# A change to a kernel

A Trainium2 kernel in Tile. Each change is traced through the code before it is run; then its result is given, and at the end why.

## The inputs

From the reference program:

~~~python
kernel_name = 'mk_macaron_d1_jaxref_r4_d3e0fe'
_drawn_inputs = setup_inputs
def setup_inputs(seed: int=0):
    np.random.seed(seed)
    _w = jnp.asarray
    def _L0_attn_setup():
        import jax, jax.numpy as jnp
        import numpy as np
        B_SZ, T, D_IN, H = (8, 256, 256, 256)
        key = jax.random.key(seed)
        ks = jax.random.split(key, 9)
        lim_u = 1.0 / np.sqrt(D_IN)
        return {'x': jax.random.normal(ks[0], (B_SZ, T, D_IN), dtype=jnp.float32), 'W_u': jax.random.uniform(ks[1], (H, D_IN), jnp.float32, -lim_u, lim_u), 'b_u': jax.random.uniform(ks[2], (H,), jnp.float32, -lim_u, lim_u), 'W_g': jax.random.uniform(ks[3], (H, D_IN), jnp.float32, -lim_u, lim_u), 'b_g': jax.random.uniform(ks[4], (H,), jnp.float32, -lim_u, lim_u), 'A': jnp.eye(H, dtype=jnp.float32) * 0.6, 'Bm': jax.random.normal(ks[5], (H, H), dtype=jnp.float32), 'Cm': jax.random.normal(ks[6], (H, H), dtype=jnp.float32), 'D': jax.random.normal(ks[7], (H,), dtype=jnp.float32)}
    _L0_attn_in = _L0_attn_setup()
    def _L0_ffn_setup():
        import math
        import jax, jax.numpy as jnp
        from jax import lax
        import numpy as np
        E = 16
        K = 2
        CF = 1.25
        key = jax.random.key(seed)
        k0, k1, k2, k3, k4 = jax.random.split(key, 5)
        B, S, D, H = (2, 512, 256, 256)
        scale = 0.02
        return {'x': jax.random.normal(k0, (B, S, D), dtype=jnp.float32), 'router_w': jax.random.normal(k1, (D, E), dtype=jnp.float32) * scale, 'gate_w': jax.random.normal(k2, (E, D, H), dtype=jnp.float32) * scale, 'up_w': jax.random.normal(k3, (E, D, H), dtype=jnp.float32) * scale, 'down_w': jax.random.normal(k4, (E, H, D), dtype=jnp.float32) * scale}
    _L0_ffn_in = _L0_ffn_setup()
    _d = {'L0_attn_x': _L0_attn_in['x'], 'L0_attn_W_u': _L0_attn_in['W_u'], 'L0_attn_b_u': _L0_attn_in['b_u'], 'L0_attn_W_g': _L0_attn_in['W_g'], 'L0_attn_b_g': _L0_attn_in['b_g'], 'L0_attn_A': _L0_attn_in['A'], 'L0_attn_Bm': _L0_attn_in['Bm'], 'L0_attn_Cm': _L0_attn_in['Cm'], 'L0_attn_D': _L0_attn_in['D'], 'L0_ffn_router_w': _L0_ffn_in['router_w'], 'L0_ffn_gate_w': _L0_ffn_in['gate_w'], 'L0_ffn_up_w': _L0_ffn_in['up_w'], 'L0_ffn_down_w': _L0_ffn_in['down_w']}
    _x0 = _d['L0_attn_x']
    _d['L0_attn_x'] = jax.random.normal(jax.random.fold_in(jax.random.key(seed), 1), (4, 2048, 256), dtype=_x0.dtype)
    del _x0
    return _d
def setup_inputs(seed=0):
    import zlib
    import numpy as np
    out = dict(_drawn_inputs(seed))
    spreads = {}
    factors = {'L0_attn_b_g': 3.414,
     'L0_attn_D': 3.651,
     'L0_ffn_router_w': 8.0,
     'L0_ffn_gate_w': 8.0,
     'L0_ffn_up_w': 8.0,
     'L0_ffn_down_w': 8.0}
    for name, (base, spread) in spreads.items():
        noise = np.random.default_rng([zlib.crc32(name.encode()), seed]).standard_normal(out[name].shape)
        drawn = base * np.exp(spread * noise) if base else spread * noise
        out[name] = jnp.asarray(drawn.astype(out[name].dtype))
    for name, factor in factors.items():
        out[name] = (out[name] * factor).astype(out[name].dtype)
    return out
~~~

## The kernel

This version passes the check below. Parts that the changes do not touch are left out, as marked.

~~~python
from contextlib import ExitStack, nullcontext
import concourse.bass as bass
import concourse.tile as tile
from concourse import mybir
from concourse._compat import with_exitstack
from concourse.masks import make_identity, make_upper_triangular
F32 = mybir.dt.float32
I32 = mybir.dt.int32
AF = mybir.ActivationFunctionType
ALU = mybir.AluOpType
AX = mybir.AxisListType
PSUM = bass.MemoryType.PSUM
DRAM = bass.MemoryType.DRAM
P = 128
D = 256
KC = D // P
# ... lines 17 to 31 stand in the diff
C_TOK, C_EXP, C_W = D, D + 1, D + 3
# ... lines 33 to 39 stand in the diff
    return ap.unsqueeze(1).to_broadcast([ap.shape[0], n, *ap.shape[1:]])
def weave(a, all_a, b, all_b):
    ta = tb = 0.0
    while a is not None or b is not None:
        if b is None or (a is not None and ta * all_b <= tb * all_a):
            step = next(a, None)
            if step is None:
                a = None
            else:
                ta += step
        else:
            step = next(b, None)
            if step is None:
                b = None
            else:
                tb += step
        yield
def run(steps):
    for _ in steps:
        pass
def spread(half, steps):
# ... lines 61 to 69 stand in the diff
            ins,
            a.name,
            mybir.DependencyInfo(mybir.DependencyClass.Sync, mybir.DependencyReason.DATA),
            reason="rows in common",
        )
    tc.declare_no_dep(ins, group=group, keep=list(after), reason="no rows in common")
    tc.add_to_no_dep_group(group, ins)
@with_exitstack
def macaron_kernel(ctx: ExitStack, tc: tile.TileContext, t: dict, out: bass.AP):
    nc = tc.nc
    const = ctx.enter_context(tc.tile_pool(name="const", bufs=1))
    dram = ctx.enter_context(tc.tile_pool(name="dram", bufs=1, space=DRAM))
# ... lines 82 to 89 stand in the diff
    make_identity(nc, ident)
    before = const.tile([P, P], F32, name="before")
    make_upper_triangular(nc, before, val=1.0, diag=False)
    ones = const.tile([P, P], F32, name="ones")
    nc.vector.memset(ones, 1.0)
    rev = const.tile([P, E], F32, name="rev")
    padio = const.tile([P, E], F32, name="padio")
    blk = const.tile([P, NB + 1], F32, name="blk")
    spare = const.tile([P, 1], F32, name="spare")
# ... lines 99 to 112 stand in the diff
            nc.vector.tensor_copy(dst, i)
        up = cp.tile([P, E], F32, name="up")
        nc.vector.tensor_scalar(up, rev, -1.0, float(E), ALU.mult, ALU.add)
        nc.vector.tensor_tensor(tri, over_first(up, E), over_last(up, E), ALU.is_le)
    pad = const.tile([P, ROW], F32, name="pad")
    nc.vector.memset(pad, 0.0)
    nc.vector.memset(pad[:, C_EXP : C_EXP + K], -1.0)
    nc.vector.tensor_copy(pad[:, C_TOK : C_TOK + 1], spare)
    rw = const.tile([P, KC, 32], F32, name="rw")
    nc.vector.memset(rw, 0.0)
    nc.scalar.dma_start(rw[:, :, :E], t["router_w"].rearrange("(k p) e -> p k e", p=P))
    def load_experts(pool):
        w_gu = pool.tile([P, E, KC, 2, D], F32, name="w_gu")
        w_dn = pool.tile([P, E, KC, D], F32, name="w_dn")
        for e in range(0, E, 4):
            s = slice(e, e + 4)
            for n, w in enumerate(("gate_w", "up_w")):
# ... lines 130 to 138 left out
    def tile_stats(pool, mv, s, x):
        st = pool.tile([P, nc.vector.BN_STATS_DIM], F32, name="st", bufs=2)
        nc.vector.bn_stats(st, x)
        nc.vector.bn_aggr(mv[:, s, :], st)
    def norm_scale(pool, mv):
        n = mv.shape[1]
        ve = pool.tile([P, n], F32, name="ve")
        nc.vector.tensor_scalar_add(ve, mv[:, :, 1], EPS)
        r = pool.tile([P, n], F32, name="r")
        ri = r.bitcast(I32)
        nc.vector.tensor_single_scalar(ri, ve.bitcast(I32), 1, ALU.logical_shift_right)
        nc.vector.tensor_scalar(ri, ri, -1.0, float(0x5F3759DF), ALU.mult, ALU.add)
        for i in range(3):
            q = pool.tile([P, n], F32, name="q")
            nc.vector.scalar_tensor_tensor(q, r, -0.5, r, ALU.mult, ALU.mult)
            nc.vector.tensor_tensor(q, q, ve, ALU.mult)
            rn = pool.tile([P, n], F32, name=f"rn{i}")
            nc.vector.scalar_tensor_tensor(rn, q, 1.5, r, ALU.add, ALU.mult)
            r = rn
            yield 0.6
        return r
# ... lines 160 to 170 stand in the diff
            self.one = self.whole.enter_context(tc.tile_pool(name=f"fone{f}", bufs=1))
            self.fe = self.one.tile([P, NB + 1], F32, name="fe")
            self.fr = self.one.tile([P, NB + 1], F32, name="fr")
            nc.vector.memset(self.fe, 0.0)
            nc.vector.memset(self.fr, 0.0)
            self.full = self.one.tile([P, E], F32, name="full0")
            nc.vector.memset(self.full, 0.0)
            self.past = self.one.tile([P, K * E], F32, name="past0")
            nc.vector.memset(self.past, 0.0)
            self.n = None
            self.b = 0
            self.loads, self.maps = [], []
            self.xes, self.xts, self.wts, self.hs, self.hts, self.es = {}, {}, {}, {}, {}, {}
            self.scatter(dummy, pad, 0)
        def open_front(self, rows, ps_t, ps_l):
            enter, f = self.front.enter_context, self.f
            self.sm = enter(tc.tile_pool(name=f"fsm{f}", bufs=1))
# ... lines 188 to 193 stand in the diff
                out_offset=bass.IndirectOffsetOnAxis(ap=idx, axis=0),
                in_=src,
                in_offset=None,
            ).ins
            only_after(tc, f"rows{self.f}", i, [])
            self.scatters[g].append(i)
        def scatter_next(self, upto=None):
            while self.waiting and (upto is None or self.waiting[0][2] <= upto):
                self.scatter(*self.waiting.pop(0))
# ... lines 203 to 219 stand in the diff
                        nc.vector.memset(xn[:, :, C_W + K :], 0.0)
# ... lines 221 to 227 stand in the diff
                                xn[:, :, C_TOK], tok[:, g, q * QT : (q + 1) * QT]
# ... lines 229 to 235 stand in the diff
                    for k in range(KC):
                        nc.tensor.transpose(
                            pt[:, k, :], rows[q][:, i, k * P : (k + 1) * P], ident
# ... lines 239 to 245 stand in the diff
                            nc.tensor.matmul(
                                lt[32 * c : 32 * (c + 1), 0, :],
                                lhsT=rw[:, k, :],
                                rhs=xts[q][:, k, c, :],
                                start=k == 0,
                                stop=k == KC - 1,
# ... lines 252 to 299 stand in the diff
                if b % 2:
                    yield 0.4
            own = sm.tile([P, K * E], F32, name="own")
# ... lines 303 to 309 stand in the diff
            nc.vector.scalar_tensor_tensor(pk, pk, 0.5, over_last(rs, K), ALU.mult, ALU.mult)
            pr = self.ps_t.tile([P, KC, P], F32, name="pt").rearrange("p k c -> p (k c)")
            base, tot = pr[:, : K * E], pr[:, P : P + K * E]
            nc.tensor.matmul(base, lhsT=before, rhs=own, start=True, stop=False)
            nc.tensor.matmul(base, lhsT=ones, rhs=self.past, start=False, stop=True)
            nc.tensor.matmul(tot, lhsT=ones, rhs=past, start=True, stop=True)
            self.past = past
            cnt = sm.tile([P, 2, K, E], F32, name="cnt")
            cntf = cnt.rearrange("p n k e -> p n (k e)")
            nc.scalar.copy(cntf[:, 0], base)
            nc.scalar.copy(cntf[:, 1], tot)
# ... lines 321 to 352 stand in the diff
                for i in range(QT):
                    for k in range(K):
                        j = q * QT + i
                        self.waiting.append((row[:, j, k : k + 1], rows[q][:, i, :], g))
                self.scatter_next()
                yield 0.4
            n = sm.tile([P, E], F32, name="n", bufs=2)
            nc.vector.tensor_tensor(n, cnt[:, 1, 0, :], cnt[:, 1, 1, :], ALU.add)
            self.n = n
            ni = sm.tile([P, E], I32, name="ni")
            nc.vector.tensor_copy(ni, n)
            nc.vector.tensor_single_scalar(ni, ni, 7, ALU.logical_shift_right)
            full = sm.tile([P, E], F32, name="full", bufs=3)
            nc.vector.tensor_copy(full, ni)
            new = sm.tile([P, E], F32, name="new", bufs=2)
            nc.vector.tensor_tensor(new, full, self.full, ALU.subtract)
# ... lines 369 to 385 stand in the diff
            nc.vector.tensor_reduce(base, old, AX.X, ALU.add)
            tr = sm.tile([P, E, E], F32, name="tr")
            nc.vector.tensor_tensor(tr, tri, over_first(new, E), ALU.mult)
            yield 0.6
            end = sm.tile([P, E], F32, name="end")
            nc.vector.tensor_reduce(end, tr, AX.X, ALU.add)
            nc.vector.tensor_scalar(end, end, base[:, 0:1], None, ALU.add)
            yield 0.7
            q = sm.tile([P, E], F32, name="qb")
            nc.vector.tensor_tensor(q, old, new, ALU.add)
            nc.vector.tensor_tensor(q, q, end, ALU.subtract)
            dq = sm.tile([P, E], F32, name="dq")
            nc.vector.memset(dq[:, E - 1 : E], 0.0)
            nc.vector.tensor_tensor(dq[:, : E - 1], q[:, 1:], q[:, : E - 1], ALU.subtract)
            yield 0.6
            le = sm.tile([P, w, E], F32, name="le")
            nc.vector.tensor_tensor(le, over_first(end, w), over_last(bs, E), ALU.is_le)
            yield 0.7
            eb = sm.tile([P, w], F32, name="eb")
            nc.vector.tensor_reduce(eb, le, AX.X, ALU.add)
            yield 0.7
            nc.vector.tensor_tensor(le, le, over_first(dq, w), ALU.mult)
            yield 0.7
            mb = sm.tile([P, w], F32, name="mb")
            nc.vector.tensor_reduce(mb, le, AX.X, ALU.add)
            yield 0.7
            nc.vector.scalar_tensor_tensor(mb, mb, q[:, 0:1], bs, ALU.add, ALU.add)
            row = sm.tile([P, w], F32, name="rowb")
            nc.vector.tensor_scalar_mul(row, eb, float(REGION))
            nc.vector.scalar_tensor_tensor(row, mb, float(P), row, ALU.mult, ALU.add)
            yield 0.7
            ok = sm.tile([P, w], F32, name="ok")
            nc.vector.tensor_scalar(ok, bs, base[:, 0:1], None, ALU.is_ge)
            nc.vector.scalar_tensor_tensor(
                ok, eb, float(E) - 0.5, ok, ALU.is_lt, ALU.mult
            )
            yield 0.4
            for dst, src in ((self.fe, eb), (self.fr, row)):
# ... lines 424 to 430 stand in the diff
                )
                nc.vector.tensor_tensor(
                    self.fr[:, lo:hi], self.fr[:, lo:hi], none, ALU.add
                )
        def end_groups(self):
            sm = self.sm
# ... lines 437 to 449 stand in the diff
        def open_experts(self, w_gu, w_dn, alone):
            enter = self.back.enter_context
            f = self.f
            self.w_gu, self.w_dn = w_gu, w_dn
            self.xep = enter(tc.tile_pool(name=f"exe{f}", bufs=6))
            self.wp = enter(tc.tile_pool(name=f"ew{f}", bufs=2))
# ... lines 456 to 462 stand in the diff
            nc.vector.tensor_copy(emap, self.fe[0:1, lo:hi])
            nc.vector.tensor_copy(rmap, self.fr[0:1, lo:hi])
            nc.vector.tensor_copy(eb, self.fe[:, lo:hi])
            for i in range(hi - lo):
# ... lines 467 to 473 stand in the diff
            xe = self.xep.tile([P, ROW], F32, name="xe")
            load = nc.sync.dma_start(xe, self.x_disp[bass.ds(row, P), :]).ins
            only_after(tc, f"rows{self.f}", load, sum(self.scatters[: g + 1], []))
            loads.append(load)
            self.xes[b] = xe
        def turn_block(self, b):
            xe = self.xes[b]
            pt = self.ps_1.tile([P, KC, P], F32, name="bt")
            for k in range(KC):
                nc.tensor.transpose(pt[:, k, :], xe[:, k * P : (k + 1) * P], ident)
            xt = self.wp.tile([P, KC, P], F32, name="xt")
            nc.scalar.copy(xt, pt)
            self.xts[b] = xt
        def weigh_block(self, b):
            xe, wp = self.xes.pop(b), self.wp
            _, _, eb, g = self.maps[b]
            wk = wp.tile([P, K], F32, name="wk")
            w = wp.tile([P, 1], F32, name="w", bufs=8)
            nc.vector.scalar_tensor_tensor(
                wk,
                xe[:, C_EXP : C_EXP + K],
                eb,
                xe[:, C_W : C_W + K],
                ALU.is_equal,
                ALU.mult,
# ... lines 499 to 505 stand in the diff
                nc.vector.tensor_tensor(off, off, at, ALU.add)
                at = off
            to = wp.tile([P, 1], I32, name="to", bufs=8)
            nc.vector.scalar_tensor_tensor(
                to, xe[:, C_EXP + 1 : C_EXP + 2], eb, at, ALU.is_equal, ALU.add
            )
            self.wts[b] = w, to
        def blocks(self, upto):
            wp, ahead = self.wp, AHEAD
            if self.b == 0:
                for b in range(ahead):
                    self.load_block(b)
                self.turn_block(0)
                self.weigh_block(0)
            last = NB + 2 if upto == NB else upto
            while self.b < last:
                i = self.b
                self.b += 1
                if i + ahead < NB:
                    self.load_block(i + ahead)
                if i < NB:
# ... lines 527 to 539 left out
                self.scatter_next()
                yield 1.75
                if 1 <= i <= NB:
                    pht = self.ps_1.tile([P, KC, P], F32, name="pht")
                    for k in range(KC):
                        nc.tensor.transpose(
                            pht[:, k, :], self.hs[i - 1][:, k * P : (k + 1) * P], ident
# ... lines 547 to 549 left out
                    nc.scalar.copy(ht, pht)
                    self.hts[i - 1] = ht
                if i < NB:
                    h = wp.tile([P, D], F32, name="h")
                    nc.vector.tensor_tensor(h, hg, gu[:, 1, :], ALU.mult)
                    self.hs[i] = h
                if i + 1 < NB:
                    self.turn_block(i + 1)
                self.scatter_next()
                yield 0.45
                if i >= 2:
# ... lines 561 to 582 left out
                    self.puts.append(put)
                if i < NB:
                    self.es[i] = e
                if i + 1 < NB:
                    self.weigh_block(i + 1)
                self.scatter_next()
# ... lines 589 to 604 left out
    def powers(pool, psum):
        a, a_t, c_t = (load_square(pool, n) for n in ("A", "A_t", "Cm_t"))
        def times(lhsT, rhs, name):
            dst = pool.tile([P, KC, D], F32, name=name, bufs=2)
            for h in range(KC):
                ps = psum.tile([P, D], F32, name="pp")
                product(ps, lhsT, lambda k: rhs[:, k, :], h)
                nc.scalar.copy(dst[:, h, :], ps)
            return dst
        def keep(dst, src):
            nc.scalar.dma_start(dst, src.rearrange("p k d -> p (k d)"))
        m, mt, g = a, a_t, c_t
        for i in range(10):
            mt, m = times(m, mt, "mt"), times(mt, m, "m") if i < 9 else None
            yield 3.6
            if i >= 2:
                keep(pow_d[i - 2], mt)
            if i < HALF:
# ... lines 623 to 642 stand in the diff
                ) as pps:
# ... lines 644 to 663 stand in the diff
        aw = enter(tc.tile_pool(name="aw", bufs=1, side="right"))
        wu_t, wg_t, bm_t, a_t, cm_t = (
            load_square(aw, n) for n in ("Wu_t", "Wg_t", "Bm_t", "A_t", "Cm_t")
        )
        bias = {}
        for n in ("b_u", "b_g"):
            bias[n] = aw.tile([P, KC], F32, name=n)
            nc.scalar.dma_start(bias[n], t[n])
        d_b = aw.tile([P, D], F32, name="d_b")
        nc.scalar.dma_start(d_b, t["D"].partition_broadcast(P))
        pow_t = aw.tile([P, 8, KC, D], F32, name="pow_t")
        nc.scalar.dma_start(
            pow_t.rearrange("p n k d -> p n (k d)"), pow_d.rearrange("n p d -> p n d")
        )
        ca_t = aw.tile([P, HALF, KC, D], F32, name="ca_t")
        nc.scalar.dma_start(
            ca_t.rearrange("p n k d -> p n (k d)"), ca_d.rearrange("n p d -> p n d")
        )
        yp = enter(tc.tile_pool(name="ry", bufs=3, side="right"))
        sp = enter(tc.tile_pool(name="rs", bufs=1, side="right"))
        xnp = enter(tc.tile_pool(name="rxn", bufs=LAG + 1, side="right"))
        xtp = enter(tc.tile_pool(name="rxt", bufs=2, side="right"))
        up = enter(tc.tile_pool(name="ru", bufs=6, side="right"))
        cp = enter(tc.tile_pool(name="rc", bufs=2, side="right"))
        ps_t = enter(tc.tile_pool(name="rpt", bufs=2, space=PSUM))
        ps_l = enter(tc.tile_pool(name="rpl", bufs=1, space=PSUM))
        ps_u = enter(tc.tile_pool(name="rpu", bufs=3, space=PSUM))
        ps_f = enter(tc.tile_pool(name="rpf", bufs=1, space=PSUM))
        half2.open_front(6, ps_t, ps_l)
        nc.vector.tensor_scalar_mul(bm_t, bm_t, 0.5)
        nc.vector.tensor_scalar_mul(bias["b_g"], bias["b_g"], 0.5)
        xs, us, carries, mids = {}, {}, {}, {}
        def inputs(b):
            mv = sp.tile([P, GT, 2], F32, name="mv")
            xs[b], us[b] = [], []
            for q in range(NQ):
                x = xp.tile([P, QT, D], F32, name="x")
                xh = x.rearrange("p (h i) d -> p h i d", h=2)
                nc.sync.dma_start(xh, paired(x_in, b, q))
                for h in range(2):
                    y = yp.tile([P, 2, K, D], F32, name="y")
                    half1.outputs(
                        y,
                        lambda rows: rows.rearrange(
                            "(g p h q i k) d -> g q h p i k d", p=P, h=2, q=NQ, i=2, k=K
                        )[b, q, h],
                    )
                    for k in range(K):
                        nc.vector.tensor_tensor(xh[:, h], xh[:, h], y[:, :, k, :], ALU.add)
                        yield 0.6
                for i in range(QT):
                    tile_stats(sp, mv, q * QT + i, x[:, i, :])
                    yield 0.6
                xs[b].append(x)
            r = yield from norm_scale(sp, mv)
            xns, xts = {}, {}
            for s in range(GT + LAG + QT + 1):
                if s < GT:
                    q, i = divmod(s, QT)
                    xns[s] = xnp.tile([P, D], F32, name="xn")
                    normalize(xns[s], xs[b][q][:, i, :], mv, r, s)
                    if i == QT - 1:
                        nc.gpsimd.tensor_tensor(xs[b][q], xs[b][q], over_first(d_b, QT), ALU.add)
                    yield 0.5
                if 0 <= s - LAG < GT:
                    q, i = divmod(s - LAG, QT)
                    if i == 0:
                        xts[q] = xtp.tile([P, KC, QT, P], F32, name="xt")
                    pt = ps_t.tile([P, KC, P], F32, name="pt")
                    for k in range(KC):
                        nc.tensor.transpose(
                            pt[:, k, :], xns[s - LAG][:, k * P : (k + 1) * P], ident
                        )
                    nc.scalar.copy(xts[q][:, :, i, :], pt)
                    yield 0.3
                q, i = divmod(s - LAG - QT, QT)
                if i == 0 and 0 <= q < NQ:
                    u = up.tile([P, KC, 2, 2, P], F32, name="u")
                    for h in range(KC):
                        ps = ps_u.tile([P, QT * P], F32, name="ps")
# ... lines 744 to 751 left out
                    for h in range(KC):
                        ps = ps_u.tile([P, QT * P], F32, name="ps")
                        product(ps, wg_t, lambda k: xts[q][:, k].rearrange("p i c -> p (i c)"), h)
                        tg = xtp.tile([P, QT * P], F32, name="tg")
# ... lines 756 to 759 left out
                        nc.vector.scalar_tensor_tensor(uh, tg, 1.0, uh, ALU.add, ALU.mult)
                        yield 1.75
                    us[b].append(u)
        def states(b):
            def step(k, j):
                return us[b][j // 2][:, k, :, j % 2, :]
            for j in range(HALF):
                ps = [ps_f.tile([P, 2, P], F32, name=f"f{h}") for h in range(KC)]
                for h in range(KC):
                    product(ps[h], bm_t, lambda k: step(k, j), h, stop=j == 0)
                    yield 0.9
                for h in range(KC):
                    if j:
                        product(ps[h], a_t, lambda k: step(k, j - 1), h, start=False)
                    nc.scalar.copy(step(h, j), ps[h])
# ... lines 775 to 777 left out
            for h in range(KC):
                ps = ps_f.tile([P, 2, P], F32, name=f"f{h}")[:, 0]
                product(ps, pow_t[:, 0], lambda k: step(k, HALF - 1)[:, 0], h)
                nc.vector.tensor_tensor(
                    carry[:, h, 1:], ps, step(h, HALF - 1)[:, 1], ALU.add
                )
                yield 0.5
            for i in range(7):
# ... lines 786 to 791 left out
                for h in range(KC):
                    dst = carry[:, h, 1 + s :]
                    nc.vector.tensor_tensor(dst, ps[h][:, :n], dst, ALU.add)
                yield 0.5
            mid = mids[b] = cp.tile([P, KC, P], F32, name="mid")
            for h in range(KC):
                ps = ps_f.tile([P, 2, P], F32, name=f"f{h}")[:, 0]
                product(ps, pow_t[:, 0], lambda k: carry[:, k, 0:P], h)
                nc.vector.tensor_tensor(mid[:, h], ps, step(h, HALF - 1)[:, 0], ALU.add)
                yield 0.5
        def outputs(b):
            n = 0
            for q in range(NQ):
                x = xs[b][q]
                for c in range(2):
                    for i in range(2):
# ... lines 808 to 824 left out
                                stop=k == KC - 1,
                            )
                        xj = x[:, 2 * c + i, :]
                        nc.vector.tensor_tensor(xj, ps, xj, ALU.add)
                        yield 1.75
                nc.sync.dma_start(
                    paired(x_mid, b, q), x.rearrange("p (h i) d -> p h i d", h=2)
                )
        with tc.manual_schedule(engines=in_order):
            run(inputs(0))
            for b in range(BATCH):
                front = half2.group(b - 1, xs[b - 1]) if b else iter(())
                run(weave(states(b), 42.0, spread(half2, front), 55.0))
# ... lines 838 to 844 stand in the diff
    ) as xfp:
        w_gu, w_dn = load_experts(wpool)
        half2.open_experts(w_gu, w_dn, True)
        n = NTOK // (8 * P)
        def in_eights(rows):
            return rows.rearrange("(n p j) d -> n p j d", p=P, j=8)
        xf = [xfp.tile([P, 8, D], F32, name="x") for _ in range(n)]
        for i in range(n):
            nc.sync.dma_start(xf[i], in_eights(x_mid)[i])
        with tc.manual_schedule(engines=in_order):
            run(half2.blocks(NB))
        half2.back.close()
        with tc.tile_pool(name="yo", bufs=3) as yop:
            for i in range(n):
                for j in range(0, 8, 4):
                    y = yop.tile([P, 4, K, D], F32, name="y")
                    half2.outputs(
                        y,
                        lambda rows: rows.rearrange("(n p j k) d -> n p j k d", p=P, j=8, k=K)[
# ... lines 864 to 866 left out
                    for k in range(K):
                        x = xf[i][:, j : j + 4, :]
                        nc.vector.tensor_tensor(x, x, y[:, :, k, :], ALU.add)
                nc.scalar.dma_start(in_eights(out.flatten_outer_dims())[i], xf[i])
    half2.whole.close()
# ... lines 872 to 885 left out
):
    import numpy as np
    import concourse.bacc as bacc
    from concourse.bass_utils import run_bass_kernel_spmd
    def turned(w):
        return np.ascontiguousarray(np.asarray(w).T)
# ... lines 892 to 915 left out
    out = nc.dram_tensor("out_dram", (BATCH, T, D), F32, kind="ExternalOutput").ap()
# ... lines 917 to 920 left out
~~~

## The check

Each version is built for the chip and then run in the instruction-level simulator with its race detector on. The run must end, and the outputs must be finite and agree with the reference within bounds. A version can fail by a data race, a semaphore race, a deadlock, NaN or inf, wrong values, a read of memory that it has not written, or a refusal by the build. The simulator fills memory that was never written with NaN and refuses most reads of bytes that still belong to an earlier tile. Tile gives a tile its slot at its first write; tiles of one tag take their slots in the order in which the code first writes them, while other ready work may be reordered; a deadlock over slots is found when the kernel is built.

## Change 1, to the kernel above

~~~diff
--- before.py
+++ after.py
@@ -17,15 +17,11 @@
 E = 16
 K = 2
 NTOK = 8192
-GT = 16
 QT = 4
-NQ = GT // QT
-NG = NTOK // (GT * P)
 CAPACITY = 1280
 REGION = NTOK + P
 NB = (NTOK * K + E * (P - 1)) // P
-PER_GROUP = GT * K
-LAST = NB - (PER_GROUP * NG - (E - 1))
+LAST = NB - (NTOK * K // P - (E - 1))
 EPS = 1e-5
 LAG = 3
 AHEAD = 5
@@ -33,7 +29,13 @@
 ROW = D + 8
 BATCH = 4
 T = NTOK // BATCH
+GT = T // P
+NQ = GT // QT
+GT1 = 8
 HALF = GT // 2
+TOT=[]
+import atexit
+atexit.register(lambda: print(sum(c for b,c in TOT if c<100),[b for b,c in TOT if c==100][:1], TOT[-5:]))
 def over_last(ap, n):
     return ap.unsqueeze(len(ap.shape)).to_broadcast([*ap.shape, n])
 def over_first(ap, n):
@@ -61,9 +63,6 @@
     for step in steps:
         half.scatter_next()
         yield step
-def window(g):
-    first = max(0, PER_GROUP * g - (E - 1))
-    return first, (NB if g == NG else PER_GROUP * (g + 1) - (E - 1))
 def only_after(tc, group, ins, after):
     for a in after:
         tc.add_manual_dep(
@@ -82,8 +81,8 @@
     in_order = {mybir.EngineType.PE, mybir.EngineType.Activation, mybir.EngineType.DVE}
     x_in = t["x"].flatten_outer_dims()
     x_mid = dram.tile([NTOK, D], F32, name="x_mid")
-    def straight(rows, g, q):
-        return rows.rearrange("(g p q i) d -> g q p i d", p=P, q=NQ, i=QT)[g, q]
+    def straight(rows, gt, g, q):
+        return rows.rearrange("(g p q i) d -> g q p i d", p=P, q=gt // QT, i=QT)[g, q]
     def paired(rows, g, q):
         return rows.rearrange("(g p h q i) d -> g q p h i d", p=P, h=2, q=NQ, i=2)[g, q]
     ident = const.tile([P, P], F32, name="ident")
@@ -99,14 +98,18 @@
     dummy = const.tile([P, 1], I32, name="dummy")
     tri = const.tile([P, E, E], F32, name="tri")
     nc.gpsimd.iota(dummy, pattern=[[0, 1]], base=E * REGION, channel_multiplier=1)
-    tok = const.tile([P, NG, GT], F32, name="tok")
+    toks = {
+        1: const.tile([P, NTOK // (P * GT1), GT1], F32, name="tok1"),
+        2: const.tile([P, BATCH, GT], F32, name="tok2"),
+    }
     with tc.tile_pool(name="count", bufs=1) as cp:
         for dst, pattern, base, by_p in (
             (rev, [[-1, E]], E, 0),
             (padio, [[REGION, E]], 0, 1),
             (blk, [[1, NB + 1]], 0, 0),
             (spare, [[0, 1]], K * NTOK, 1),
-            (tok, [[K * P * GT, NG], [K, GT]], 0, K * GT),
+            (toks[1], [[K * P * GT1, NTOK // (P * GT1)], [K, GT1]], 0, K * GT1),
+            (toks[2], [[K * P * GT, BATCH], [K, GT]], 0, K * GT),
         ):
             i = cp.tile(list(dst.shape), I32, name="i")
             nc.gpsimd.iota(i, pattern=pattern, base=base, channel_multiplier=by_p)
@@ -160,11 +163,12 @@
     def normalize(dst, src, mv, r, s):
         nc.vector.tensor_scalar(dst, src, mv[:, s, 0:1], r[:, s : s + 1], ALU.subtract, ALU.mult)
     class Half:
-        def __init__(self, f, pair):
-            self.f, self.pair = f, pair
+        def __init__(self, f, gt):
+            self.f, self.pair = f, f == 2
+            self.gt, self.ng, self.per_group = gt, NTOK // (gt * P), gt * K
             self.x_disp = dram.tile([E * REGION + P, ROW], F32, name=f"x_disp{f}")
             self.puts = []
-            self.scatters = [[] for _ in range(NG + 1)]
+            self.scatters = [[] for _ in range(self.ng + 1)]
             self.waiting = []
             self.y_disp = dram.tile([K * NTOK + LAST * P, D], F32, name=f"y_disp{f}")
             self.whole, self.front, self.back = ExitStack(), ExitStack(), ExitStack()
@@ -188,6 +192,9 @@
             self.xn = enter(tc.tile_pool(name=f"fxn{f}", bufs=rows))
             self.xt = enter(tc.tile_pool(name=f"fxt{f}", bufs=2))
             self.ps_t, self.ps_l = ps_t, ps_l
+        def window(self, g):
+            first = max(0, self.per_group * g - (E - 1))
+            return first, (NB if g == self.ng else self.per_group * (g + 1) - (E - 1))
         def scatter(self, idx, src, g):
             i = nc.gpsimd.indirect_dma_start(
                 out=self.x_disp[:, :],
@@ -203,17 +210,18 @@
                 if upto is None:
                     return
         def group(self, g, pieces):
-            sm = self.sm
-            mv = sm.tile([P, GT, 2], F32, name="mv")
-            for q in range(NQ):
+            sm, gt = self.sm, self.gt
+            nq, tok = gt // QT, toks[self.f]
+            mv = sm.tile([P, gt, 2], F32, name="mv")
+            for q in range(nq):
                 for i in range(QT):
                     tile_stats(sm, mv, q * QT + i, pieces[q][:, i, :])
                     yield 0.6
             r = yield from norm_scale(sm, mv)
-            lg = self.ps_l.tile([P, NQ, QT, 32], F32, name="lg")
+            lg = self.ps_l.tile([P, nq, QT, 32], F32, name="lg")
             rows, xts = {}, {}
-            for s in range(GT + LAG + 4):
-                if s < GT:
+            for s in range(gt + LAG + 4):
+                if s < gt:
                     q, i = divmod(s, QT)
                     if i == 0:
                         xn = rows[q] = self.xn.tile([P, QT, ROW], F32, name="xn")
@@ -221,7 +229,7 @@
                         if self.pair:
                             nc.vector.tensor_copy(
                                 xn[:, :, C_TOK].rearrange("p (h i) -> p h i", h=2),
-                                tok[:, g].rearrange("p (h q i) -> p q h i", h=2, q=NQ)[:, q],
+                                tok[:, g].rearrange("p (h q i) -> p q h i", h=2, q=nq)[:, q],
                             )
                         else:
                             nc.vector.tensor_copy(
@@ -229,7 +237,7 @@
                             )
                     normalize(rows[q][:, i, 0:D], pieces[q][:, i, :], mv, r, s)
                 q, i = divmod(s - LAG, QT)
-                if 0 <= s - LAG < GT:
+                if 0 <= s - LAG < gt:
                     if i == 0:
                         xts[q] = self.xt.tile([P, KC, QT, P], F32, name="xt")
                     pt = self.ps_t.tile([P, KC, P], F32, name="pt")
@@ -239,7 +247,7 @@
                         )
                     nc.scalar.copy(xts[q][:, :, i, :], pt)
                 q, i = divmod(s - LAG - QT, QT)
-                if i == 0 and 0 <= q < NQ:
+                if i == 0 and 0 <= q < nq:
                     lt = self.ps_t.tile([P, KC, P], F32, name="pt")
                     for k in range(KC):
                         for c in range(QT):
@@ -252,48 +260,48 @@
                             )
                     ls = self.xt.tile([P, P], F32, name="ls")
                     nc.scalar.copy(ls, lt[:, 0, :])
-                if i == 2 and 0 <= q < NQ:
+                if i == 2 and 0 <= q < nq:
                     nc.tensor.transpose(lg[:, q].rearrange("p i e -> p (i e)"), ls, ident)
                 yield 0.5
             lg = lg.rearrange("p q i e -> p (q i) e")[:, :, :E]
-            top = sm.tile([P, GT, K], F32, name="top")
-            sel = sm.tile([P, GT, K], F32, name="sel")
-            oh = sm.tile([P, GT, K, E], F32, name="oh")
+            top = sm.tile([P, gt, K], F32, name="top")
+            sel = sm.tile([P, gt, K], F32, name="sel")
+            oh = sm.tile([P, gt, K, E], F32, name="oh")
             rest = lg
             for k in range(K):
                 nc.vector.tensor_reduce(top[:, :, k], rest, AX.X, ALU.max)
                 yield 0.5
-                eq = sm.tile([P, GT, E], F32, name="eq")
+                eq = sm.tile([P, gt, E], F32, name="eq")
                 nc.vector.tensor_tensor(eq, rest, over_last(top[:, :, k], E), ALU.is_equal)
                 yield 0.5
-                nc.vector.tensor_tensor(eq, eq, over_first(rev, GT), ALU.mult)
+                nc.vector.tensor_tensor(eq, eq, over_first(rev, gt), ALU.mult)
                 yield 0.5
                 nc.vector.tensor_reduce(sel[:, :, k], eq, AX.X, ALU.max)
                 yield 0.5
                 nc.vector.tensor_tensor(
-                    oh[:, :, k, :], over_first(rev, GT), over_last(sel[:, :, k], E), ALU.is_equal
+                    oh[:, :, k, :], over_first(rev, gt), over_last(sel[:, :, k], E), ALU.is_equal
                 )
                 yield 0.5
                 if k < K - 1:
-                    rest = sm.tile([P, GT, E], F32, name="rest")
+                    rest = sm.tile([P, gt, E], F32, name="rest")
                     nc.vector.scalar_tensor_tensor(
                         rest, oh[:, :, k, :], -1e30, lg, ALU.mult, ALU.add
                     )
                     yield 0.5
-            p = sm.tile([P, GT, E], F32, name="p")
+            p = sm.tile([P, gt, E], F32, name="p")
             nc.vector.tensor_tensor(p, lg, over_last(top[:, :, 0], E), ALU.subtract)
-            pk = sm.tile([P, GT, K], F32, name="pk")
+            pk = sm.tile([P, gt, K], F32, name="pk")
             nc.vector.tensor_tensor(pk, top, over_last(top[:, :, 0], K), ALU.subtract)
             nc.scalar.activation(p, p, AF.Exp)
             nc.scalar.activation(pk, pk, AF.Exp)
             yield 0.8
-            rk = sm.tile([P, GT, K, E], F32, name="rk")
+            rk = sm.tile([P, gt, K, E], F32, name="rk")
             rkf = rk.rearrange("p s k e -> p s (k e)")
             ohf = oh.rearrange("p s k e -> p s (k e)")
             if self.pair:
-                order = sorted(range(GT), key=lambda s: (s // 2 % 2, s // QT, s % 2))
+                order = sorted(range(gt), key=lambda s: (s // 2 % 2, s // QT, s % 2))
             else:
-                order = list(range(GT))
+                order = list(range(gt))
             nc.vector.memset(rkf[:, order[0], :], 0.0)
             for a, b in zip(order, order[1:]):
                 nc.vector.tensor_tensor(rkf[:, b, :], rkf[:, a, :], ohf[:, a, :], ALU.add)
@@ -303,7 +311,7 @@
             nc.vector.tensor_tensor(own, rkf[:, order[-1], :], ohf[:, order[-1], :], ALU.add)
             past = self.one.tile([P, K * E], F32, name=f"past{1 + g}")
             nc.vector.tensor_tensor(past, self.past, own, ALU.add)
-            rs = sm.tile([P, GT], F32, name="rs")
+            rs = sm.tile([P, gt], F32, name="rs")
             nc.vector.tensor_reduce(rs, p, AX.X, ALU.add)
             yield 0.9
             nc.vector.reciprocal(rs, rs)
@@ -321,32 +329,32 @@
             yield 0.4
             yield 0.1
             yield 0.1
-            nc.vector.tensor_tensor(rkf, rkf, over_first(cntf[:, 0], GT), ALU.add)
+            nc.vector.tensor_tensor(rkf, rkf, over_first(cntf[:, 0], gt), ALU.add)
             yield 0.7
-            both = sm.tile([P, GT, E], F32, name="both")
+            both = sm.tile([P, gt, E], F32, name="both")
             nc.vector.tensor_tensor(both, rk[:, :, 0, :], rk[:, :, 1, :], ALU.add)
             yield 0.5
-            m = sm.tile([P, GT, K, E], F32, name="m")
+            m = sm.tile([P, gt, K, E], F32, name="m")
             for k in range(K):
                 nc.vector.tensor_tensor(m[:, :, k, :], oh[:, :, k, :], both, ALU.mult)
                 yield 0.5
-            pos = sm.tile([P, GT, K], F32, name="pos")
+            pos = sm.tile([P, gt, K], F32, name="pos")
             nc.vector.tensor_reduce(pos, m, AX.X, ALU.add)
             yield 0.7
             nc.vector.tensor_tensor(rk, rk, oh, ALU.mult)
             yield 0.7
-            mine = sm.tile([P, GT, K], F32, name="mine")
+            mine = sm.tile([P, gt, K], F32, name="mine")
             nc.vector.tensor_reduce(mine, rk, AX.X, ALU.add)
             yield 0.7
-            rowf = sm.tile([P, GT, K], F32, name="rowf")
+            rowf = sm.tile([P, gt, K], F32, name="rowf")
             nc.vector.scalar_tensor_tensor(rowf, sel, -float(REGION), pos, ALU.mult, ALU.add)
-            row = sm.tile([P, GT, K], I32, name="row")
+            row = sm.tile([P, gt, K], I32, name="row")
             nc.vector.tensor_scalar_add(row, rowf, float(E * REGION))
-            ex = sm.tile([P, GT, K], F32, name="ex")
+            ex = sm.tile([P, gt, K], F32, name="ex")
             nc.vector.tensor_scalar(ex, sel, -1.0, float(E), ALU.mult, ALU.add)
             nc.vector.scalar_tensor_tensor(pk, mine, float(CAPACITY), pk, ALU.is_lt, ALU.mult)
             yield 0.8
-            for q in range(NQ):
+            for q in range(nq):
                 s = slice(q * QT, (q + 1) * QT)
                 nc.vector.tensor_copy(rows[q][:, :, C_W : C_W + K], pk[:, s, :])
                 nc.vector.tensor_copy(rows[q][:, :, C_EXP : C_EXP + K], ex[:, s, :])
@@ -369,17 +377,17 @@
             old, self.full = self.full, full
             yield 0.9
             yield from self.list_blocks(g, old, new)
-            if g == NG - 1:
+            if g == self.ng - 1:
                 yield from self.end_groups()
             self.make_maps(g)
             yield 0.5
-            if g == NG - 1:
-                self.make_maps(NG)
+            if g == self.ng - 1:
+                self.make_maps(self.ng)
                 yield 0.5
         def list_blocks(self, g, old, new):
             sm = self.sm
-            lo = max(0, PER_GROUP * g - (E - 1))
-            hi = min(PER_GROUP * (g + 1), NB + 1) if g < NG else NB + 1
+            lo = max(0, self.per_group * g - (E - 1))
+            hi = min(self.per_group * (g + 1), NB + 1) if g < self.ng else NB + 1
             w = hi - lo
             bs = blk[:, lo:hi]
             base = sm.tile([P, 1], F32, name="base")
@@ -424,7 +432,7 @@
                 nc.vector.tensor_tensor(src, src, ok, ALU.mult)
                 nc.vector.tensor_tensor(dst[:, lo:hi], dst[:, lo:hi], src, ALU.add)
                 yield 0.4
-            if g == NG:
+            if g == self.ng:
                 none = sm.tile([P, w], F32, name="none")
                 nc.vector.tensor_scalar(
                     none, bs, end[:, E - 1 : E], float(E * REGION), ALU.is_ge, ALU.mult
@@ -437,13 +445,13 @@
             padr = sm.tile([P, E], I32, name="padr")
             nc.vector.tensor_tensor(padr, self.n, padio, ALU.add)
             for e in range(E):
-                self.waiting.append((padr[:, e : e + 1], pad, NG))
+                self.waiting.append((padr[:, e : e + 1], pad, self.ng))
             new = sm.tile([P, E], F32, name="new", bufs=2)
             nc.vector.scalar_tensor_tensor(
                 new, self.full, -float(P), self.n, ALU.mult, ALU.add
             )
             nc.vector.tensor_single_scalar(new, new, 0.5, ALU.is_ge)
-            yield from self.list_blocks(NG, self.full, new)
+            yield from self.list_blocks(self.ng, self.full, new)
         def outputs(self, dst, src):
             load = nc.sync.dma_start(dst, src(self.y_disp[0 : K * NTOK, :])).ins
             only_after(tc, f"outputs{self.f}", load, self.puts)
@@ -456,7 +464,7 @@
             self.ps = enter(tc.tile_pool(name=f"ep{f}", bufs=2, space=PSUM))
             self.ps_1 = enter(tc.tile_pool(name=f"eo{f}", bufs=2 if alone else 1, space=PSUM))
         def make_maps(self, g):
-            lo, hi = window(g)
+            lo, hi = self.window(g)
             emap = self.one.tile([1, hi - lo], I32, name=f"emap{g}")
             rmap = self.one.tile([1, hi - lo], I32, name=f"rmap{g}")
             eb = self.one.tile([P, hi - lo], F32, name=f"ebs{g}")
@@ -467,7 +475,6 @@
                 self.maps.append((emap[0:1, i : i + 1], rmap[0:1, i : i + 1], eb[:, i : i + 1], g))
         def load_block(self, b):
             _, rmap, _, g = self.maps[b]
-            self.scatter_next(g)
             loads = self.loads
             with tc.issue_after(loads[-4]) if b >= 4 else nullcontext():
                 row = nc.sync.value_load(rmap, min_val=0, max_val=E * REGION)
@@ -499,7 +506,7 @@
                 accum_out=w,
             )
             at = xe[:, C_TOK : C_TOK + 1]
-            if g == NG:
+            if g == self.ng:
                 off = wp.tile([P, 1], F32, name="off")
                 m = b - (NB - LAST)
                 nc.vector.tensor_scalar(off, at, float(K * NTOK), float(m * P), ALU.is_ge, ALU.mult)
@@ -623,20 +630,36 @@
                 g = times(a, g, "ca")
                 keep(ca_d[i], g)
                 yield 1.8
-    half1 = Half(1, False)
+    half1 = Half(1, GT1)
     with tc.tile_pool(name="weights1", bufs=1, side="right") as wpool:
         with tc.tile_pool(name="xp", bufs=6) as xp, tc.tile_pool(
-            name="h1t", bufs=1, space=PSUM
+            name="h1t", bufs=2, space=PSUM
         ) as ps_t, tc.tile_pool(name="h1l", bufs=1, space=PSUM) as ps_l:
-            half1.open_front(7, ps_t, ps_l)
+            half1.open_front(6, ps_t, ps_l)
+            ng = half1.ng
             def load_pieces(g):
                 pieces = []
-                for q in range(NQ):
+                for q in range(GT1 // QT):
                     x = xp.tile([P, QT, D], F32, name="x")
-                    nc.sync.dma_start(x, straight(x_in, g, q))
+                    nc.sync.dma_start(x, straight(x_in, GT1, g, q))
                     pieces.append(x)
                 return pieces
-            pieces = load_pieces(0)
+            pieces = [load_pieces(g) for g in range(3)]
+            def groups(first, last):
+                for g in range(first, last):
+                    yield from half1.group(g, pieces[g])
+                    if len(pieces) < ng:
+                        pieces.append(load_pieces(len(pieces)))
+            def first_two():
+                one, two = groups(0, 1), groups(1, 2)
+                for i, step in enumerate(one):
+                    half1.scatter_next()
+                    yield step
+                    if i >= GT1:
+                        yield next(two)
+                for step in two:
+                    half1.scatter_next()
+                    yield step
             with tc.manual_schedule(engines=in_order):
                 with tc.tile_pool(name="pw", bufs=1) as pwp, tc.tile_pool(
                     name="pwps", bufs=3, space=PSUM
@@ -644,20 +667,19 @@
                     pw = powers(pwp, pps)
                     next(pw)
                     w_gu, w_dn = load_experts(wpool)
-                    run(weave(half1.group(0, pieces), 50.0, pw, 50.0))
+                    run(weave(first_two(), 60.0, pw, 50.0))
                 half1.open_experts(w_gu, w_dn, False)
-                def groups():
-                    for g in range(1, NG):
-                        yield from half1.group(g, load_pieces(g))
-                side, time = groups(), 0.0
+                side, time = groups(2, ng), 0.0
                 for step in half1.blocks(NB):
-                    time += step * (1.5 if half1.b < window(0)[1] else 1.0)
+                    time += step*1.4
                     while time > 0:
-                        time -= next(side, 100.0)
+                        c = next(side, 100.0)
+                        time -= c
+                        TOT.append((half1.b, c))
             half1.back.close()
             half1.front.close()
     half1.whole.close()
-    half2 = Half(2, True)
+    half2 = Half(2, GT)
     with ExitStack() as rec:
         enter = rec.enter_context
         xp = enter(tc.tile_pool(name="xs", bufs=8))
@@ -838,7 +860,7 @@
                 more = inputs(b + 1) if b + 1 < BATCH else iter(())
                 run(weave(outputs(b), 28.0, spread(half2, more), 70.0))
             run(spread(half2, half2.group(BATCH - 1, xs[BATCH - 1])))
-            half2.scatter_next(NG)
+            half2.scatter_next(half2.ng)
         half2.front.close()
     with tc.tile_pool(name="weights2", bufs=1, side="right") as wpool, tc.tile_pool(
         name="xf", bufs=8
~~~

### Trace

1. The diff in order.
- Constants: `GT` becomes 2048/128 = 16 and `NQ` 4. `GT1 = 8` is new. `NG` and `PER_GROUP` go. `LAST` uses `NTOK * K // P`. `TOT` and an `atexit` print are added.
- `window` becomes a method, and `straight` takes `gt`. `tok` becomes `toks[1]` [128, 8, 8] and `toks[2]` [128, 4, 16].
- `Half` takes `gt` and stores `ng` and `per_group`. `group`, `list_blocks`, `end_groups` and `make_maps` use them.
- `load_block` loses `self.scatter_next(g)`.
- Phase 1: PSUM pool `h1t` goes from 1 to 2 bufs, rows from 7 to 6. Three groups of pieces are loaded ahead. `first_two` interleaves groups 0 and 1. Side work is paced by `step*1.4` and logged to `TOT`.
- Phase 2 uses `Half(2, GT)` and `half2.ng`.

2. Constants by hand. NB = (16384 + 2032)//128 = 143. Before, `PER_GROUP * NG` was 32*4 = 128, and now `NTOK * K // P` = 128, so `LAST` = 143 - 113 = 30, as before. For half 2, `gt` = 16, `ng` = 4 and `per_group` = 32, the old numbers. For half 1, `ng` = 8 and `per_group` = 16. Windows are [0,1), [1,17), [17,33), ..., [97,113), [113,143). They abut, so `maps` fills in block order.

3. Token numbers. `toks[1]` has pattern `[[2048, 8], [2, 8]]` and multiplier 16, so an entry is 2*(1024g + 8p + s). `straight(x_in, 8, g, q)` puts row 1024g + 8p + 4q + i at partition p. The copy slices `q * QT : (q + 1) * QT`, which gives the same row. Both `toks` tiles are filled in the `count` loop before any group, so the names and numbers close.

4. Input pieces. `xp` has 6 bufs and each group takes 2 pieces, so three groups fill all 6. Group 3's pieces are asked for after group 0 finishes; they reuse group 0's two slots, whose reads are already written. `pieces[3]` exists before group 3 runs. Inside `first_two`, `groups(0, 1)` and `groups(1, 2)` can append one set each, giving lists 3 and 4 in order. No index fails here.

5. Does `yield next(two)` exhaust `two` early? Both groups yield the same number of steps, and `two` starts 8 steps late. It still has steps when `one` ends, so no StopIteration escapes.

6. Now the tiles that the two live groups share. `self.sm = enter(tc.tile_pool(name=f"fsm{f}", bufs=1))` gives one slot per tag unless a call overrides it. Tags with an override include `st` (2), `n` (2), `full` (3) and `new` (2). `mv = sm.tile([P, gt, 2], F32, name="mv")` has no override, so groups 0 and 1 share one `mv` slot.

7. The first trips of `first_two`. For i = 0..7, `one` does its eight `tile_stats`, each writing old `mv[:, s, :]` and yielding. At i = 8, `one` enters `norm_scale`, reads `mv[:, :, 1]` into `ve`, does the first iteration and yields. The test `if i >= GT1` is then true, so `next(two)` runs group 1's first `tile_stats`: `nc.vector.bn_aggr(mv[:, s, :], st)` is the first write to the new `mv`. At i = 9 and 10, `one` ends its iterations while `two` writes statistics 1 and 2. At i = 11, `one` reaches s = 0 and issues `normalize(...)`, a `nc.vector.tensor_scalar` that reads `mv[:, s, 0:1]` of the old tile. Those reads go on until s = 7, at i = 18.

8. Question: can the old `mv` slot be freed before the new tile's first write? Release depends on all accessors of the old tile, including the eight `normalize` reads at i = 11..18. The new tile's `bn_aggr` stands at i = 8, and both are VectorE instructions. The code runs under `with tc.manual_schedule(engines=in_order)`, and `in_order` contains `mybir.EngineType.DVE`. The write at i = 8 needs a slot that only later instructions of the same ordered engine release. VectorE cannot pass the `bn_aggr`, and the `normalize` cannot come before it. That is a cycle.

9. Could VectorE be reordered here, so that the write just slips? That would need the schedule to ignore the set named `in_order`; the purpose of `weave` and the yield costs is to fix that order. The Trainium skill's VectorE queue is strict FIFO on the chip too, so once emitted in this order nothing would move past a waiting `bn_aggr`.

10. Is `mv` the only one? `oh` also has one slot: `one` reads it in `m` and in `rk * oh`, well over 8 steps after its first write, while `two` writes its `oh` 8 steps of each later. `top` and `sel` have the same shape: `top` is read by `pk` about ten steps after its first reduce. So the 8-step lag is too short for several tags, and `mv` is met first. `rn2` escapes: `two` writes it at i = 18 after `one`'s last normalize in the same turn.

11. `self.past` and `self.full` in the overlap: `one` sets each 8 steps before `two` reads it, so their values would be in order.

12. The removed `self.scatter_next(g)`. It drained every waiting scatter of groups up to g before `only_after(..., sum(self.scatters[: g + 1], []))` listed the dependencies. Now a scatter still in `waiting` when the load is written gets no edge, and the load can read rows not yet written. About 14 steps follow the appends in a group, and `first_two` pops once per step, so groups 0 and 1 nearly or fully drain. For later groups only the block steps and group calls pop, at a pace whose exact count depends partly on lines left out. This is a possible second fault, of stale or unwritten rows.

13. PSUM. `h1t` adds one bank in phase 1. With `pw` it makes 2 + 1 + 3 = 6 of 8. Beside the expert pools the total depends on tags in left-out lines, so it is not settled here.

14. Forecast. The riskiest points are the shared one-slot tags, the lost drain, and the PSUM total. The first is certain from printed lines: the new `mv` waits on VectorE for reads that VectorE has yet to issue. The other two rest on unseen lines or pacing. The build is expected to find the slot deadlock. The `TOT` print is instrumentation around a real computation, not a stub.

Verdict before the run: it deadlocks (chance of passing: 5 in 100).

### Result

The version deadlocked.

~~~text
DeadlockException: Deadlock detected!
Tile mv_274 (needed by I-277, InstBNStatsAggregate from kernel.py::145) is waiting for a slot of tag 'mv' (without tag= or offset=, a tile's tag is its name) of pool 'fsm1' (bufs=1); all of that tag's slots are held by mv_211.
Tile x_953 (needed by I-954, InstDMACopy from kernel.py::644) is waiting for a slot of tag 'x' (without tag= or offset=, a tile's tag is its name) of pool 'xp' (bufs=6); all of that tag's slots are held by x_153, x_155, x_157, x_159, x_161, x_163.
If the tiles on a line above must be live at the same time, raise bufs= for their tag or give some of them another tag.
  line 939, in kernel: with tile.TileContext(nc) as tc:
~~~

## Trying a fix

Steps 7 and 8 found it: `mv_274`, wanted by I-277 (`bn_aggr`), waits for `mv_211` in the one slot of `fsm1`. `x_953` waits behind the six earlier pieces, whose normalizations are stalled. The repair here is a lag covering every one-slot tag in step 10.

~~~diff
--- before.py
+++ after.py
@@ -656,5 +656,5 @@
                     half1.scatter_next()
                     yield step
-                    if i >= GT1:
+                    if i >= 3 * GT1:
                         yield next(two)
                 for step in two:
~~~

At lag 24, `mv` is read until turn 18 and rewritten at 24. The longest span is `sel`, written at step 29 and read at 53; group 1 writes it at turn 53, after group 0's chunk. `oh` spans 21, `lg` 17. Group 0 has 69 steps, so 45 turns still overlap. Space is unchanged. The missing drain in `load_block` and the PSUM total rest partly on left-out lines and remain the risks. Chance of passing: 72 in 100.

The patched version passed the check.

The run confirms that the longer lag breaks the cycle, and that the PSUM total and the missing drain in `load_block` stop nothing in this check; nothing was run on a chip. The patch cures the fault: each one-slot tile is last read before group 1 writes its successor. It gives up 16 of 61 overlapped turns. The missing drain remains a place to mend, since order there rests on pacing.

## Why change 1 failed

The pool `fsm1` gives a tag one slot unless its `tile` call says otherwise, and a slot is free only after the last access to the tile that holds it. The message states the shortage, and `tc.manual_schedule(engines=in_order)` fixes VectorE's order. Before the change groups ran one after another, so every VectorE read of a group stood before the next group's writes.

On a chip. The build stops while the instructions are being ordered, so no program exists and nothing reaches a chip.

The trace in hindsight. Steps 6 to 8 decided it, and their indices recount. The result names `mv`, as step 10 expected. Step 10 left out `lg`, in the one-buffer `ps_l`: at the first lag group 1 writes it at i = 28, while group 0 reads it until i = 37. In step 12, "`first_two` pops once per step" is loose: it calls `half1.scatter_next()` once per step of `one`, and `yield next(two)` has no call beside it; the steps of `two` get a call each only after `one` has ended. The second fault that the step named did not show: the patched version passed without `self.scatter_next(g)`, which does not prove other pacings safe. Step 13 left PSUM open, and the patched version passed with the same pools, so that total was no obstacle. Step 9 rested on what `in_order` implies, which the message bears out.

To carry over. When two runs of a generator are interleaved on an in-order engine, compare, for each tag, the later run's first write with the last read of the tile whose slot it needs; with one slot, that is the earlier run's tile. If that read stands behind the write in the engine's order, as it does here when the lag is shorter than the tile's lifetime, the build deadlocks.
